# A change to a kernel

A Trainium2 kernel in raw Bass. Each change is traced through the code before it is run; then its result is given, and at the end why.

## The kernel

This version passes the check below. Parts that the changes do not touch are left out, as marked.

~~~python
import concourse.bass as bass
import concourse.mybir as mybir
from concourse.alu_op_type import AluOpType as ALU
from contextlib import ExitStack
F32, BF16, I32 = mybir.dt.float32, mybir.dt.bfloat16, mybir.dt.int32
ACT = mybir.ActivationFunctionType
AX = mybir.AxisListType
class Signal:
    def __init__(self, sem):
        self.sem, self.value = sem, 0
    def next(self, by=1):
        self.value += by
        return self.value
class Queue:
    def __init__(self):
        self.steps, self.reached = [], {}
    def wait(self, mark):
        if mark is None:
            return
        signal, value = mark
        if value > self.reached.get(signal, 0):
            self.reached[signal] = value
            self.steps.append(lambda e: e.wait_ge(signal.sem, value))
    def do(self, make, signal=None, by=1):
        if signal is None:
            self.steps.append(make)
            return None
        self.steps.append(lambda e: make(e).then_inc(signal.sem, by))
        return signal, signal.next(by)
    def play(self, engine):
        for step in self.steps:
            step(engine)
def cross_attention_pair(nc, x, xT, ctxT, mask, w0, w1, out):
    B, S, H = x.shape
    T = ctxT.shape[2]
    P = 128
    HD = 16
    NH = H // HD
    NKV = w0["Wk"].shape[1] // HD
    RANK = w0["AqT"].shape[0]
    LORA = 32.0 / RANK
    KT = H // P
    QT = S // P
    GH = 4
    UB = NH // GH
    L0 = B * UB
    UNITS = 2 * L0
    TT = 124
    NT = -(-T // TT)
    CT = 4
    CW = CT * TT
    NC = -(-T // CW)
    MW = -(-T // 4)
    NM = -(-T // MW)
    ROWS = QT * GH
    CHUNKS = ROWS * NM
    KPARTS = (0, 1, 2, 0, 1, 0)
    MROW = 6 * HD
    KMAX, KEXP = MROW + 1, MROW + 3
    VW = HD + 1
    VCOLS = 8 * VW + 15
    NEG = -1.0e30
    SCALE = HD ** -0.5
    EPS = 1e-5
    LEAD = 10
    LAG = 2
    def tile(i):
        return i * TT, min(TT, T - i * TT)
    ctx = ExitStack()
    with ctx:
        def sb(name, shape, dt=F32):
            return ctx.enter_context(nc.sbuf_tensor(name, shape, dt))
        def sig(name):
            return Signal(ctx.enter_context(nc.semaphore(name)))
        ctx_sb = sb("ctx_sb", [P, KT, T])
        k_stack = sb("k_stack", [KEXP, 12, T], BF16)
        k_parts = sb("k_parts", [P, 3, T], BF16)
        full = sb("full", [P, 2, CW])
        rest = sb("rest", [P, CW])
        v_sb = sb("v_sb", [P, 2, NT, VCOLS])
        p_sb = sb("p_sb", [P, 6, 512])
        wq = sb("wq", [P, KT, H])
        wo = sb("wo", [P, KT, H])
        wk0 = sb("wk0", [P, KT, NKV * HD])
        wv0 = sb("wv0", [P, KT, NKV * HD])
        wk1 = sb("wk1", [P, KT, H])
        wv1 = sb("wv1", [P, KT, H])
# ... lines 88 to 94 left out
        att_t = sb("att_t", [P, KT, S])
        row_bias = sb("row_bias", [P, 5, H])
        col_bias = sb("col_bias", [P, KT])
        ident = sb("ident", [P, P])
        ident16 = sb("ident16", [P, P], BF16)
        valid_rows = sb("valid_rows", [NT, B, TT])
        valid = sb("valid", [TT, B, NT])
        neg_row = sb("neg_row", [B, T], BF16)
# ... lines 103 to 108 left out
        lora_a = att_t[0:RANK, :, :].rearrange("p k s -> p (k s)")
        lora_b = att[0:RANK, :, :].rearrange("p q h -> p (q h)")
        mask_rows = p_sb[0:B, 0:4, :].rearrange("p a n -> p (a n)")[:, 0:T].bitcast(I32)
        mask_tiles = p_sb[0:NT, 4:6, :].rearrange("p a n -> p (a n)")[:, 0:B * TT].bitcast(I32)\
            .rearrange("p (b t) -> p b t", b=B)
        score_bank = [ctx.enter_context(nc.psum_tensor(f"score{i}", [P, 512], F32)) for i in range(3)]
        max_bank = [ctx.enter_context(nc.psum_tensor(f"max{i}", [P, 512], F32)) for i in range(2)]
        value_bank = ctx.enter_context(nc.psum_tensor("value", [P, 512], F32))
        QROWS = QT * 8
        work_bank = [ctx.enter_context(nc.psum_tensor(f"work{i}", [P, 512], F32)) for i in range(2)]
# ... lines 119 to 126 left out
        s_act = sig("s_act")
        s_dve = sig("s_dve")
        s_split = sig("s_split")
        s_ones = sig("s_ones")
        s_w = {n: sig(f"s_w_{n}") for n in ("lora_a", "lora_b", "wq", "wk0", "wv0", "wo", "wk1", "wv1",
                                            "wq1", "wo1", "rows", "cols", "mask", "x")}
        s_ctx = [sig(f"s_ctx{c}") for c in range(NC)]
        s_xt = [sig(f"s_xt{i}") for i in range(2)]
        s_kst = [sig(f"s_kst{i}") for i in range(3)]
        s_out = sig("s_out")
        pe, act, dve, pool, sp = Queue(), Queue(), Queue(), Queue(), Queue()
        def load(dst, src, signal):
            return sp.do(lambda e: e.dma_start(dst, src), signal, 16)
        work_free = [None, None]
        work_turn = [0]
        later = []
        filling = [False]
        def work():
            assert not filling[0]
            n = work_turn[0] % 2
            work_turn[0] += 1
            for entry in [x for x in later if x[0] == n]:
                later.remove(entry)
                entry[1]()
            pe.wait(work_free[n])
            return n, work_bank[n]
        def work16():
            n, _ = work()
            return n, work_bank16[n]
        def flush():
            while later:
                later.pop(0)[1]()
        def const(make):
            mark = pool.do(make, s_const)
            pool.wait(mark)
            return mark
        const(lambda e: e.memset(ident[:, :], 0.0))
        ident_done = const(lambda e: e.affine_select(
            out=ident[:, :], in_=ident[:, :], compare_op=ALU.not_equal, fill=1.0, base=0,
            pattern=[[-1, P]], channel_multiplier=1))
        tiles_zero = dve.do(lambda e: e.memset(mask_tiles, 0), s_dve)
        const(lambda e: e.memset(q_stack[MROW:KEXP, :, :, :], 1.0))
        for g in range(3):
            const(lambda e, g=g: e.memset(k_stack[MROW:KEXP, 4 * g:4 * g + 4, :], 1.0))
            stack_ones = const(lambda e, g=g: e.memset(k_stack[MROW:KMAX, 4 * g:4 * g + 4, :], 0.0))
        const(lambda e: e.memset(m_nat[:, :, :, :], 0.0))
        m_const = const(lambda e: e.memset(m_nat[:, :, :, 0:1], 1.0))
        ident16_done = const(lambda e: e.tensor_copy(ident16[:, :], ident[:, :]))
        for s in range(2):
            const(lambda e, s=s: e.memset(v_sb[:, s, :, 8 * VW:VCOLS], 0.0))
            v_const = const(lambda e, s=s: e.memset(v_sb[:, s, :, HD:8 * VW:VW], 1.0))
        def by_tile(w):
            return w.rearrange("(k p) n -> p k n", p=P)
        ctx_loaded = [None] * NC
        ctx_read = [None] * NC
        def load_ctx(b, c):
            lo, hi = c * CW, min(T, (c + 1) * CW)
            sp.wait(ctx_read[c])
            ctx_loaded[c] = load(ctx_sb[:, :, lo:hi], ctxT[b].rearrange("(k p) t -> p k t", p=P)[:, :, lo:hi],
                                 s_ctx[c])
        xt_ready = [None, None]
        xt_read = [None, None]
        def load_xt(b):
            s = b % 2
            sp.wait(xt_read[s])
            xt_ready[s] = load(xt_sb[:, s, :, :], xT[b].rearrange("(k p) s -> p k s", p=P), s_xt[s])
        offsets, widths = {}, {"k": NKV * HD, "v": NKV * HD, "q": H, "o": H}
        a_loaded = {}
        weights = {"k": (wk0, "Wk", "wk0"), "q": (wq, "Wq", "wq"), "v": (wv0, "Wv", "wv0"), "o": (wo, "Wo", "wo")}
        w_loaded, w_ready = {}, {}
        def load_w(name, dst, src):
            w_loaded[name] = load(dst[:, :, :], by_tile(src), s_w[name])
        lora_read = [None]
        def load_lora(n):
            sp.wait(lora_read[0])
            a = load(lora_a[:, 0:H], w0[f"A{n}T"], s_w["lora_a"])
            b = load(lora_b[:, 0:widths[n]], w0[f"B{n}"], s_w["lora_b"])
            a_loaded[n] = (a, b)
        def fold_lora(n):
            dst, _, name = weights[n]
            for mark in (*a_loaded[n], w_loaded[name]):
                pe.wait(mark)
                dve.wait(mark)
            for k in range(KT):
                i, bank = work()
                full_mark = pe.do(lambda e, k=k, bank=bank: e.matmul(
                    bank[:, 0:widths[n]], lora_a[:, k * P:(k + 1) * P], lora_b[:, 0:widths[n]],
                    start=True, stop=True), s_work)
                dve.wait(full_mark)
                work_free[i] = dve.do(lambda e, k=k, bank=bank: e.scalar_tensor_tensor(
                    out=dst[:, k, :], in0=bank[:, 0:widths[n]], scalar=LORA, in1=dst[:, k, :],
                    op0=ALU.mult, op1=ALU.add), s_dve)
                w_ready[name] = work_free[i]
            lora_read[0] = full_mark
        load_lora("k")
        load_w("wk0", wk0, w0["Wk"])
        load_ctx(0, 0)
        load_w("wq", wq, w0["Wq"])
        for c in range(1, NC):
            load_ctx(0, c)
        load_xt(0)
        load_w("wv0", wv0, w0["Wv"])
        sp.wait(tiles_zero)
        for b in range(B):
            load(mask_rows[b:b + 1, :], mask[b:b + 1, :], s_w["mask"])
            load(mask_tiles[0:NT - 1, b, :], mask[b, 0:(NT - 1) * TT].rearrange("(i t) -> i t", t=TT),
                 s_w["mask"])
            mask_loaded = load(mask_tiles[NT - 1:NT, b, 0:T - (NT - 1) * TT], mask[b:b + 1, (NT - 1) * TT:T],
                               s_w["mask"])
        dve.wait(mask_loaded)
        neg_done = dve.do(lambda e: e.tensor_scalar(neg_row[:, :], mask_rows, 0.0, NEG, ALU.is_equal,
                                                    ALU.mult), s_dve)
        valid_done = dve.do(lambda e: e.tensor_scalar(valid_rows[:, :, :], mask_tiles, 0.0, None,
                                                      ALU.not_equal), s_dve)
        p_free = [valid_done] * 6
        def turn_mask():
            i, bank = work()
            pe.wait(valid_done)
            pe.wait(ident_done)
            for b in range(B):
                mark = pe.do(lambda e, b=b: e.transpose(bank[0:TT, b * NT:(b + 1) * NT], valid_rows[:, b, :],
                                                        ident[0:NT, 0:NT]), s_work)
            dve.wait(mark)
            work_free[i] = dve.do(lambda e: e.tensor_copy(
                valid[:, :, :], bank[0:TT, 0:B * NT].rearrange("p (b i) -> p b i", b=B)), s_dve)
            return work_free[i]
        full_free = [None, None]
        split_turn = [0]
        def split(mark, bank, i, n, dst, bias, dst_free, done):
            s = split_turn[0] % 2
            split_turn[0] += 1
            act.wait(mark)
            act.wait(full_free[s])
            for m in dst_free:
                act.wait(m)
            act.do(lambda e: e.activation(full[:, s, 0:n], bank[:, 0:n], ACT.Identity, bias=bias), s_act)
            work_free[i] = act.do(lambda e: e.activation(dst[:, 0, :], bank[:, 0:n], ACT.Identity,
                                                         bias=bias), s_act)
            pool.wait(work_free[i])
            for m in dst_free:
                pool.wait(m)
            pool.wait((s_split, s_split.value))
            pool.do(lambda e: e.tensor_tensor(rest[:, 0:n], full[:, s, 0:n], dst[:, 0, :], ALU.subtract),
                    s_split)
            mid = pool.do(lambda e: e.tensor_tensor(dst[:, 1, :], full[:, s, 0:n], dst[:, 0, :],
                                                    ALU.subtract), s_split)
            pool.wait(mid)
            full_free[s] = pool.do(lambda e: e.tensor_tensor(dst[:, 2, :], rest[:, 0:n], dst[:, 1, :],
                                                             ALU.subtract), s_split)
            done(full_free[s])
        k_parts_ready = [None]
        k_parts_read = [None]
        v_ready = [None, None]
        v_read = [None, None]
        q_nat_ready = [None, None]
        q_nat_read = [None, None]
        def product(box, lhs, rhs, m, n, k, first_waits=(), off=0):
# ... lines 284 to 288 left out
            bank = box["bank"]
            make = lambda e: e.matmul(bank[0:m, off:off + n], lhs, rhs, start=(k == 0), stop=(k == KT - 1))
            return pe.do(make, s_work if k == KT - 1 else None)
        def k_tasks(layer, col):
            w = wk1 if layer else wk0
            tasks = []
            for c in range(NC):
                lo, hi = c * CW, min(T, (c + 1) * CW)
                box = {}
                for k in range(KT):
                    def task(c=c, k=k, lo=lo, hi=hi, box=box):
                        mark = product(box, w[:, k, col * P:(col + 1) * P], ctx_sb[:, k, lo:hi], P, hi - lo, k,
                                       (ctx_loaded[c], w_loaded["wk1"] if layer else w_ready["wk0"]))
                        if k == KT - 1:
                            ctx_read[c] = mark
                            bias = col_bias[:, col:col + 1] if layer else 0.0
                            def reader():
                                if layer:
                                    act.wait(w_loaded["cols"])
                                split(mark, box["bank"], box["i"], hi - lo, k_parts[:, :, lo:hi], bias,
                                      (k_parts_read[0],), lambda m: k_parts_ready.__setitem__(0, m))
                            later.append((box["i"], reader))
                    tasks.append(task)
            return tasks
        def q_tasks(layer, b, pair):
            tasks = []
            box, slot, col = {}, pair % 2, pair % (UB // 2)
            for q in range(QT):
                for k in range(KT):
                    def task(q=q, k=k):
                        if q:
                            filling[0] = k < KT - 1
                            pe.wait(xt_ready[b % 2])
                        lhs, rhs = xt_sb[:, b % 2, k, q * P:(q + 1) * P], wq[:, k, col * P:(col + 1) * P]
                        if q == 0:
                            product(box, lhs, rhs, P, P, k,
                                    (xt_ready[b % 2], w_loaded["wq1"] if layer else w_ready["wq"]))
                            filling[0] = True
                            return
                        bank = box["bank"]
                        mark = pe.do(lambda e: e.matmul(bank[:, q * P:(q + 1) * P], lhs, rhs, start=(k == 0),
                                                        stop=(k == KT - 1)), s_work if k == KT - 1 else None)
                        if k == KT - 1:
                            xt_read[b % 2] = mark
                            later.append((box["i"], lambda: split_q(layer, mark, box, slot, col)))
                    tasks.append(task)
            return tasks
        def split_q(layer, mark, box, slot, col):
# ... lines 337 to 352 left out
            def times(v, r):
                return v.rearrange("p n (o d) -> p n o d", o=1).broadcast_to([P, QROWS, r, HD])
# ... lines 355 to 360 left out
            mid = pool.do(lambda e: e.tensor_tensor(dst[:, :, 3:5, :], times(one, 2), dst[:, :, 0:2, :],
                                                    ALU.subtract), s_split)
            pool.wait(mid)
            full_free[s] = q_nat_ready[slot] = pool.do(lambda e: e.tensor_tensor(
                dst[:, :, 5, :], left, dst[:, :, 3, :], ALU.subtract), s_split)
        def v_tasks(layer, b, col, slot):
            w = wv1 if layer else wv0
            tasks = []
            if layer:
                def ones_task():
                    pool.wait(v_read[slot])
                    pool.wait(valid_t)
                    pool.wait(v_const)
                    ones = pool.do(lambda e: e.tensor_copy(
                        v_sb[0:TT, slot, :, HD:8 * VW:VW],
                        valid[:, b, :].rearrange("p (i o) -> p i o", o=1).broadcast_to([TT, NT, 8])), s_ones)
                    v_ones[slot] = ones
                tasks.append(ones_task)
            for i in range(NT):
                t0, tn = tile(i)
                c = i // CT
                box = {}
                for k in range(KT):
                    def task(i=i, k=k, t0=t0, tn=tn, c=c, box=box):
                        mark = product(box, ctx_sb[:, k, t0:t0 + tn], w[:, k, col * P:(col + 1) * P], tn, P, k,
                                       (ctx_loaded[c], w_loaded["wv1"] if layer else w_ready["wv0"]))
                        if k == KT - 1:
                            ctx_read[c] = mark
                            def reader():
                                act.wait(mark)
                                act.wait(v_read[slot])
                                act.wait(v_const)
                                dst = v_sb[0:tn, slot, i, 0:8 * VW].rearrange("p (h e) -> p h e", e=VW)
                                src = box["bank"][0:tn, 0:P].rearrange("p (h d) -> p h d", d=HD)
                                if layer:
                                    act.wait(valid_t)
                                    make = lambda e: e.activation(dst[:, :, 0:HD], src, ACT.Copy,
                                                                  scale=valid[0:tn, b, i:i + 1])
                                else:
                                    make = lambda e: e.activation(dst[:, :, 0:HD], src, ACT.Copy)
                                work_free[box["i"]] = v_ready[slot] = act.do(make, s_act)
                            later.append((box["i"], reader))
                    tasks.append(task)
            return tasks
        v_ones = [v_const, v_const]
        x_ready = [None] * (B * QT)
# ... lines 407 to 409 left out
                def task(q=q):
                    i, bank = work()
                    pe.wait(x_ready[b * QT + q])
                    for k in range(KT):
                        mark = pe.do(lambda e, k=k: e.transpose(
                            bank[:, k * P:(k + 1) * P], x_sb[:, b * QT + q, k * P:(k + 1) * P], ident[:, :]),
                            s_work if k == KT - 1 else None)
                    def reader():
                        act.wait(mark)
                        act.wait(xt_read[b % 2])
                        work_free[i] = xt_ready[b % 2] = act.do(lambda e: e.activation(
                            xt_sb[:, b % 2, :, q * P:(q + 1) * P],
                            bank[:, :].rearrange("p (k s) -> p k s", k=KT), ACT.Copy), s_act)
                    later.append((i, reader))
                tasks.append(task)
            return tasks
        k_slot_ready = [None] * 3
        k_slot_read = [None] * 3
# ... lines 428 to 432 left out
        def k_place(u):
            if u < L0:
                return (u // 4) % 3, u % 4
            return (L0 // 4 + u - L0) % 3, 0
        def stack(u):
            g, _ = k_place(u)
            if u >= L0 or u % 4 == 0:
                half = 64 * (u % 2 if u >= L0 else (u // 4) % 2)
                sp.wait(k_parts_ready[0])
                sp.wait(stack_ones)
                for mark in k_slot_read[g] or ():
                    sp.wait(mark)
                for r, part in enumerate(KPARTS):
                    for h in range(4):
                        mark = load(k_stack[r * HD:(r + 1) * HD, 4 * g + h, :],
                                    k_parts[half + h * HD:half + (h + 1) * HD, part, :], s_kst[g])
                k_parts_read[0] = mark
                if u >= L0:
                    b = (u - L0) // UB
                    sp.wait(neg_done)
                    mark = load(k_stack[MROW:KMAX, 4 * g:4 * g + 4, :],
                                neg_row[b:b + 1, :].rearrange("o (a t) -> o a t", a=1)
                                .broadcast_to([1, 4, T]), s_kst[g])
                    k_parts_read[0] = mark
                k_slot_ready[g] = mark
        def turn_q(u):
            i, bank16 = work16()
            s, slot = u % 3, u // 2 % 2
            pe.wait(q_nat_ready[slot])
            pe.wait(ident16_done)
            for h in range(GH):
                for q in range(QT):
                    last = h == GH - 1 and q == QT - 1
                    mark = pe.do(lambda e, h=h, q=q: e.transpose(
                        bank16[0:MROW, (h * QT + q) * P:(h * QT + q + 1) * P],
                        q_nat[:, slot, q * 8 + GH * (u % 2) + h, :], ident16[:, :]), s_work if last else None)
            q_nat_read[slot] = mark
            def reader():
                dve.wait(mark)
                for m in q_slot_read[s] or ():
                    dve.wait(m)
                work_free[i] = q_slot_ready[s] = dve.do(lambda e: e.tensor_copy(
                    q_stack[0:MROW, s, :, :].rearrange("d h q -> d (h q)"), bank16[0:MROW, :]), s_dve)
                q_unit[s] = u
            later.append((i, reader))
# ... lines 478 to 481 left out
        def max_chunk():
            n = max_turn[0]
            u, at = n // CHUNKS, n % CHUNKS
            if u >= UNITS:
                return
            max_turn[0] += 1
            row, c = at // NM, at % NM
            h, q = row // QT, row % QT
            g, first = k_place(u)
            head = 4 * g + (first if u < L0 else h)
            lo, hi = c * MW, min(T, (c + 1) * MW)
            pe.wait(max_free[n % 2])
            pe.wait(k_slot_ready[g])
            pe.wait(q_slot_ready[u % 3])
            assert q_unit[u % 3] == u
            bank = max_bank[n % 2]
            mark = pe.do(lambda e: e.matmul(bank[:, 0:hi - lo], q_stack[0:KMAX, u % 3, h, q * P:(q + 1) * P],
                                            k_stack[0:KMAX, head, lo:hi], start=True, stop=True), s_rows)
            dve.wait(mark)
            max_free[n % 2] = dve.do(lambda e: e.tensor_reduce(
                chunk_max[:, u % 2, row, c:c + 1], bank[:, 0:hi - lo], AX.X, ALU.max), s_chunk)
            if at == CHUNKS - 1:
                max_done[u % 3] = mark
                dve.wait(max_free[n % 2])
                dve.wait(m_nat_read[u % 2])
                neg = dve.do(lambda e: e.tensor_reduce(neg_max[:, u % 2, :], chunk_max[:, u % 2, :, :], AX.X,
                                                       ALU.max, negate=True), s_dve)
                dve.wait(neg)
                dve.wait(m_const)
                high = dve.do(lambda e: e.tensor_copy(m_nat[:, u % 2, :, 1], neg_max[:, u % 2, :]), s_dve)
                dve.wait(high)
                low = dve.do(lambda e: e.tensor_tensor(m_nat[:, u % 2, :, 2], neg_max[:, u % 2, :],
                                                       m_nat[:, u % 2, :, 1], ALU.subtract), s_dve)
                turns.append(lambda: max_rows(u, low))
        turns = []
        def turn_all():
            while turns and not filling[0]:
                turns.pop(0)()
        def max_rows(u, low):
            i, bank16 = work16()
            pe.wait(low)
            for row in range(ROWS):
                mark = pe.do(lambda e, row=row: e.transpose(
                    bank16[MROW:MROW + 32, row * P:(row + 1) * P], m_nat[:, u % 2, row, :], ident16[:, :],
                    tile_position=(0, MROW)), s_work if row == ROWS - 1 else None)
            m_nat_read[u % 2] = mark
            s = u % 3
            def reader():
                dve.wait(mark)
                for m in q_slot_read[s] or ():
                    dve.wait(m)
                dve.wait(max_done[s])
                work_free[i] = m_slot_ready[s] = dve.do(lambda e: e.tensor_copy(
                    q_stack[MROW:KEXP, s, :, :].rearrange("d h q -> d (h q)"), bank16[MROW:KEXP, :]), s_dve)
                m_unit[s] = u
            later.append((i, reader))
# ... lines 538 to 596 left out
        o_read = [None, None]
        recip_turn = [0]
        att_ready = [None]
        att_read = [None]
        def finish(u, done):
            s = u % 2
            dve.wait(done)
            dve.wait(o_read[s])
            value_free[0] = dve.do(lambda e: e.tensor_copy(o_sb[:, s, :], value_bank[:, 0:S]), s_dve)
            copied = value_free[0]
            h0 = GH * (u % UB)
            def turn():
# ... lines 609 to 615 left out
                def reader():
                    dve.wait(mark)
                    dve.wait(att_read[0])
                    inv = dve.do(lambda e: e.reciprocal(recip[:, s, :, :], view[:, :, :, HD]), s_dve)
                    dve.wait(inv)
                    for q in range(QT):
                        m = dve.do(lambda e, q=q: e.tensor_tensor(
                            att[:, q, h0 * HD:(h0 + GH) * HD].rearrange("p (h d) -> p h d", h=GH),
                            view[:, q, :, 0:HD],
                            recip[:, s, q, :].rearrange("p (h o) -> p h o", o=1).broadcast_to([P, GH, HD]),
                            ALU.mult), s_dve)
                    work_free[i] = att_ready[0] = m
                later.append((i, reader))
            turns.append(turn)
        att_t_ready = [None] * QT
        att_t_read = [None]
        def out_tasks(layer, b):
            tasks = []
            ready = [None]
            def first():
                ready[0] = att_ready[0]
                if layer:
                    dve.wait(att_ready[0])
                    dve.wait(w_loaded["rows"])
                    for q in range(QT):
                        ready[0] = dve.do(lambda e, q=q: e.tensor_tensor(
                            att[:, q, :], att[:, q, :], row_bias[:, 0, :], ALU.add), s_dve)
            tasks.append(first)
            for q in range(QT):
                def task(q=q):
                    i, bank = work()
                    pe.wait(ready[0])
                    for k in range(KT):
                        mark = pe.do(lambda e, k=k: e.transpose(
                            bank[:, k * P:(k + 1) * P], att[:, q, k * P:(k + 1) * P], ident[:, :]),
                            s_work if k == KT - 1 else None)
                    att_read[0] = mark
                    def reader():
                        act.wait(mark)
                        act.wait(att_t_read[0])
                        work_free[i] = att_t_ready[q] = act.do(lambda e: e.activation(
                            att_t[:, :, q * P:(q + 1) * P], bank[:, :].rearrange("p (k s) -> p k s", k=KT),
                            ACT.Copy), s_act)
                    later.append((i, reader))
                tasks.append(task)
            for q in range(QT):
                box = {}
                for k in range(KT):
                    def task(q=q, k=k, box=box):
                        mark = product(box, att_t[:, k, q * P:(q + 1) * P], wo[:, k, :], P, H, k,
                                       (att_t_ready[q], w_loaded["wo1"] if layer else w_ready["wo"]))
                        if k < KT - 1:
                            return
                        wo_read[0] = mark
                        if q == QT - 1:
                            att_t_read[0] = mark
                        later.append((box["i"], lambda: (norm if layer else add)(b, q, mark, box)))
                    tasks.append(task)
            return tasks
# ... lines 675 to 684 left out
            def step(make):
                m = dve.do(make, s_dve)
                dve.wait(m)
                return m
# ... lines 689 to 704 left out
        def run(tasks):
            for t in tasks:
                t()
            flush()
        fold_lora("k")
        run(k_tasks(0, 0))
        load_lora("q")
        fold_lora("q")
        run(q_tasks(0, 0, 0))
        stack(0)
        run(q_tasks(0, 0, 1))
        turn_q(0)
        turn_q(1)
        flush()
        load_lora("v")
        fold_lora("v")
        valid_t = turn_mask()
        load_w("wo", wo, w0["Wo"])
        load_lora("o")
        load_w("wk1", wk1, w1["Wk"])
# ... lines 725 to 731 left out
        for n in range(CHUNKS + LEAD):
            max_chunk()
            if n < len(v0):
                v0[n]()
            turn_all()
        flush()
        for t in v0[CHUNKS + LEAD:]:
            t()
        fold_lora("o")
        flush()
        def after_value(u):
            tasks = []
            if u % UB == 0 and u > 0:
                b = u // UB - 1
                tasks += out_tasks(b // B, b % B)
            v = u + 2
            if v % 2 == 0 and L0 <= v < UNITS:
                b = (v - L0) // UB
                vt = v_tasks(1, b, v % UB // 2, v // 2 % 2)
                tasks += vt
                if v % UB == UB - 2 and b + 1 < B:
                    for c in range(NC):
                        tasks.append(lambda c=c: load_ctx(b + 1, c))
            return tasks
        def window(u):
            tasks = []
            if u == L0 + 1:
                def task():
                    sp.wait(wo_read[0])
                    load_w("wo1", wo, w1["Wo"])
                tasks.append(task)
            if u < L0 - UB:
                b = u // UB + 1
                at = u % UB
                vt, kt = v_tasks(0, b, 0, b % 2), k_tasks(0, 0)
                if at == 0:
                    for c in range(NC):
                        tasks.append(lambda c=c: load_ctx(b, c))
# ... lines 770 to 773 left out
                elif at < 6:
                    n = KT * -(-len(kt) // (3 * KT))
                    tasks += kq_parts.setdefault(b, kt)[(at - 3) * n:(at - 2) * n]
            if u == L0 - 6:
                for c in range(NC):
                    tasks.append(lambda c=c: load_ctx(0, c))
            v = u + 3
            if v % 2 == 0 and 4 <= v < UNITS:
                layer, b = v // L0, v % L0 // UB
                if layer:
                    tasks += k_tasks(1, v % UB // 2)
                tasks += q_tasks(layer, b, v // 2)
                if v == L0 - 2:
                    def task():
                        sp.wait(xt_read[(B - 1) % 2])
                        load_w("wq1", wq, w1["Wq"])
# ... lines 790 to 795 left out
        for u in range(UNITS):
# ... lines 797 to 799 left out
            ran = 0
            base = max_turn[0]
            for i in range(NT):
                if i == LAG:
                    while filling[0]:
                        tasks[ran]()
                        ran += 1
                    if u + 2 < UNITS:
                        turn_q(u + 2)
                    tasks[ran:ran] = after_value(u)
                goal = base + CHUNKS * (i + 1) // NT
                scores(u, i, 0)
                flush()
# ... lines 813 to 817 left out
                while ran < mid:
                    tasks[ran]()
                    ran += 1
                    turn_all()
                if max_turn[0] < goal and max_turn[0] < UNITS * CHUNKS:
                    max_chunk()
                waiting.append((u, i))
                if len(waiting) > LAG:
                    values(*waiting.pop(0))
                while ran < upto:
                    tasks[ran]()
                    ran += 1
                    turn_all()
                while max_turn[0] < goal and max_turn[0] < UNITS * CHUNKS:
                    max_chunk()
                while turns:
                    if filling[0]:
                        tasks[ran]()
                        ran += 1
                    turn_all()
                flush()
        while waiting:
            values(*waiting.pop(0))
        turn_all()
        flush()
        run(out_tasks(1, B - 1))
        sp.wait((s_out, s_out.value))
        block = ctx.enter_context(nc.Block())
        block.sync(lambda e: sp.play(e))
        block.tensor(lambda e: pe.play(e))
# ... lines 848 to 850 left out
def kernel(**inputs):
# ... lines 852 to 855 left out
    H = a["x"].shape[2]
# ... lines 857 to 872 left out
    t = {k: nc.dram_tensor(k, v.shape, mybir.dt.from_np(v.dtype), kind="ExternalInput").ap()
         for k, v in arrays.items()}
    out = nc.dram_tensor("out", a["x"].shape, F32, kind="ExternalOutput").ap()
    w0 = {k[3:]: v for k, v in t.items() if k.startswith("l0_")}
# ... lines 877 to 880 left out
~~~

## The check

Each version is built for the chip and then run in the instruction-level simulator with its race detector on. The run must end, and the outputs must be finite and agree with the reference within bounds. A version can fail by a data race, a semaphore race, a deadlock, NaN or inf, wrong values, a read of memory that it has not written, or a refusal by the build. The simulator fills memory that was never written with NaN and refuses most reads of bytes that still belong to an earlier tile. The race detector takes semaphore waits and drains, with what follows from them, as order. Queue order serves between TensorE's matmuls and transposes, except in the row-tile case below; on another engine it does not order a compute instruction's write after an earlier compute instruction's read, whatever the distance. It also counts as data races, when nothing orders them, two engines on one PSUM bank and 32-partition quadrant, reads included; two matmuls from different row tiles of one tiling mode into one bank and quadrant; and two Pool instructions in which different Q7 cores both read or both write the same 16 partitions, the cores being counted from each operand's start partition. A wait on an engine's compute instruction covers its earlier compute instructions. Most reads of SBUF or PSUM bytes last written under another tensor's name are refused, padding included.

## Change 1, to the kernel above

~~~diff
--- before.py
+++ after.py
@@ -73,8 +73,9 @@
         def sig(name):
             return Signal(ctx.enter_context(nc.semaphore(name)))
         ctx_sb = sb("ctx_sb", [P, KT, T])
-        k_stack = sb("k_stack", [KEXP, 12, T], BF16)
-        k_parts = sb("k_parts", [P, 3, T], BF16)
+        k_flat = sb("k_flat", [KEXP, 12 * T], BF16)
+        k_stack = k_flat[:, :].rearrange("p (h t) -> p h t", t=T)
+        k_parts = sb("k_parts", [P, 2, 3, CW], BF16)
         full = sb("full", [P, 2, CW])
         rest = sb("rest", [P, CW])
         v_sb = sb("v_sb", [P, 2, NT, VCOLS])
@@ -95,6 +96,7 @@
         att_t = sb("att_t", [P, KT, S])
         row_bias = sb("row_bias", [P, 5, H])
         col_bias = sb("col_bias", [P, KT])
+        k_dram = nc.dram_tensor("k_dram", [2, 3, P, T], BF16, kind="Internal").ap()
         ident = sb("ident", [P, P])
         ident16 = sb("ident16", [P, P], BF16)
         valid_rows = sb("valid_rows", [NT, B, TT])
@@ -128,10 +130,11 @@
         s_dve = sig("s_dve")
         s_split = sig("s_split")
         s_ones = sig("s_ones")
-        s_w = {n: sig(f"s_w_{n}") for n in ("lora_a", "lora_b", "wq", "wk0", "wv0", "wo", "wk1", "wv1",
+        s_w = {n: sig(f"s_w_{n}") for n in ("lora_a0", "lora_b0", "lora_a1", "lora_b1", "wq", "wk0", "wv0", "wo", "wk1", "wv1",
                                             "wq1", "wo1", "rows", "cols", "mask", "x")}
         s_ctx = [sig(f"s_ctx{c}") for c in range(NC)]
         s_xt = [sig(f"s_xt{i}") for i in range(2)]
+        s_kdw = [sig(f"s_kdw{i}") for i in range(2)]
         s_kst = [sig(f"s_kst{i}") for i in range(3)]
         s_out = sig("s_out")
         pe, act, dve, pool, sp = Queue(), Queue(), Queue(), Queue(), Queue()
@@ -164,17 +167,20 @@
         ident_done = const(lambda e: e.affine_select(
             out=ident[:, :], in_=ident[:, :], compare_op=ALU.not_equal, fill=1.0, base=0,
             pattern=[[-1, P]], channel_multiplier=1))
-        tiles_zero = dve.do(lambda e: e.memset(mask_tiles, 0), s_dve)
         const(lambda e: e.memset(q_stack[MROW:KEXP, :, :, :], 1.0))
-        for g in range(3):
-            const(lambda e, g=g: e.memset(k_stack[MROW:KEXP, 4 * g:4 * g + 4, :], 1.0))
-            stack_ones = const(lambda e, g=g: e.memset(k_stack[MROW:KMAX, 4 * g:4 * g + 4, :], 0.0))
         const(lambda e: e.memset(m_nat[:, :, :, :], 0.0))
         m_const = const(lambda e: e.memset(m_nat[:, :, :, 0:1], 1.0))
         ident16_done = const(lambda e: e.tensor_copy(ident16[:, :], ident[:, :]))
         for s in range(2):
             const(lambda e, s=s: e.memset(v_sb[:, s, :, 8 * VW:VCOLS], 0.0))
             v_const = const(lambda e, s=s: e.memset(v_sb[:, s, :, HD:8 * VW:VW], 1.0))
+        ONE_ONE = 0x3F803F80
+        stack_ones = [None] * 3
+        def constant_rows(g):
+            rows = k_flat[:, 4 * g * T:4 * (g + 1) * T].bitcast(I32)
+            ones = dve.do(lambda e: e.memset(rows[MROW:KEXP, :], ONE_ONE), s_dve)
+            dve.wait(ones)
+            stack_ones[g] = dve.do(lambda e: e.memset(rows[MROW:KMAX, :], 0), s_dve)
         def by_tile(w):
             return w.rearrange("(k p) n -> p k n", p=P)
         ctx_loaded = [None] * NC
@@ -196,36 +202,42 @@
         w_loaded, w_ready = {}, {}
         def load_w(name, dst, src):
             w_loaded[name] = load(dst[:, :, :], by_tile(src), s_w[name])
-        lora_read = [None]
+        lora_read = [None, None]
+        lora_slot = {"k": 0, "q": 1, "v": 0, "o": 1}
         def load_lora(n):
-            sp.wait(lora_read[0])
-            a = load(lora_a[:, 0:H], w0[f"A{n}T"], s_w["lora_a"])
-            b = load(lora_b[:, 0:widths[n]], w0[f"B{n}"], s_w["lora_b"])
+            s = lora_slot[n]
+            sp.wait(lora_read[s])
+            a = load(lora_a[:, s * H:(s + 1) * H], w0[f"A{n}T"], s_w[f"lora_a{s}"])
+            b = load(lora_b[:, s * H:s * H + widths[n]], w0[f"B{n}"], s_w[f"lora_b{s}"])
             a_loaded[n] = (a, b)
         def fold_lora(n):
             dst, _, name = weights[n]
+            s = lora_slot[n]
             for mark in (*a_loaded[n], w_loaded[name]):
                 pe.wait(mark)
                 dve.wait(mark)
             for k in range(KT):
                 i, bank = work()
                 full_mark = pe.do(lambda e, k=k, bank=bank: e.matmul(
-                    bank[:, 0:widths[n]], lora_a[:, k * P:(k + 1) * P], lora_b[:, 0:widths[n]],
+                    bank[:, 0:widths[n]], lora_a[:, s * H + k * P:s * H + (k + 1) * P],
+                    lora_b[:, s * H:s * H + widths[n]],
                     start=True, stop=True), s_work)
                 dve.wait(full_mark)
                 work_free[i] = dve.do(lambda e, k=k, bank=bank: e.scalar_tensor_tensor(
                     out=dst[:, k, :], in0=bank[:, 0:widths[n]], scalar=LORA, in1=dst[:, k, :],
                     op0=ALU.mult, op1=ALU.add), s_dve)
                 w_ready[name] = work_free[i]
-            lora_read[0] = full_mark
+            lora_read[s] = full_mark
         load_lora("k")
         load_w("wk0", wk0, w0["Wk"])
         load_ctx(0, 0)
+        load_lora("q")
         load_w("wq", wq, w0["Wq"])
+        load_xt(0)
         for c in range(1, NC):
             load_ctx(0, c)
-        load_xt(0)
         load_w("wv0", wv0, w0["Wv"])
+        tiles_zero = dve.do(lambda e: e.memset(mask_tiles, 0), s_dve)
         sp.wait(tiles_zero)
         for b in range(B):
             load(mask_rows[b:b + 1, :], mask[b:b + 1, :], s_w["mask"])
@@ -233,15 +245,19 @@
                  s_w["mask"])
             mask_loaded = load(mask_tiles[NT - 1:NT, b, 0:T - (NT - 1) * TT], mask[b:b + 1, (NT - 1) * TT:T],
                                s_w["mask"])
-        dve.wait(mask_loaded)
-        neg_done = dve.do(lambda e: e.tensor_scalar(neg_row[:, :], mask_rows, 0.0, NEG, ALU.is_equal,
-                                                    ALU.mult), s_dve)
-        valid_done = dve.do(lambda e: e.tensor_scalar(valid_rows[:, :, :], mask_tiles, 0.0, None,
-                                                      ALU.not_equal), s_dve)
-        p_free = [valid_done] * 6
+        masks = {}
+        def read_mask():
+            dve.wait(mask_loaded)
+            masks["neg"] = dve.do(lambda e: e.tensor_scalar(neg_row[:, :], mask_rows, 0.0, NEG, ALU.is_equal,
+                                                            ALU.mult), s_dve)
+            masks["rows"] = dve.do(lambda e: e.tensor_scalar(valid_rows[:, :, :], mask_tiles, 0.0, None,
+                                                             ALU.not_equal), s_dve)
+            for n in range(6):
+                p_free[n] = masks["rows"]
+        p_free = [None] * 6
         def turn_mask():
             i, bank = work()
-            pe.wait(valid_done)
+            pe.wait(masks["rows"])
             pe.wait(ident_done)
             for b in range(B):
                 mark = pe.do(lambda e, b=b: e.transpose(bank[0:TT, b * NT:(b + 1) * NT], valid_rows[:, b, :],
@@ -252,19 +268,18 @@
             return work_free[i]
         full_free = [None, None]
         split_turn = [0]
-        def split(mark, bank, i, n, dst, bias, dst_free, done):
+        def split(mark, bank, i, n, dst, bias, dst_free):
             s = split_turn[0] % 2
             split_turn[0] += 1
             act.wait(mark)
             act.wait(full_free[s])
-            for m in dst_free:
-                act.wait(m)
-            act.do(lambda e: e.activation(full[:, s, 0:n], bank[:, 0:n], ACT.Identity, bias=bias), s_act)
-            work_free[i] = act.do(lambda e: e.activation(dst[:, 0, :], bank[:, 0:n], ACT.Identity,
+            act.wait(dst_free)
+            work_free[i] = act.do(lambda e: e.activation(full[:, s, 0:n], bank[:, 0:n], ACT.Identity,
                                                          bias=bias), s_act)
-            pool.wait(work_free[i])
-            for m in dst_free:
-                pool.wait(m)
+            act.wait(work_free[i])
+            high = act.do(lambda e: e.activation(dst[:, 0, :], full[:, s, 0:n], ACT.Copy), s_act)
+            pool.wait(high)
+            pool.wait(dst_free)
             pool.wait((s_split, s_split.value))
             pool.do(lambda e: e.tensor_tensor(rest[:, 0:n], full[:, s, 0:n], dst[:, 0, :], ALU.subtract),
                     s_split)
@@ -273,9 +288,11 @@
             pool.wait(mid)
             full_free[s] = pool.do(lambda e: e.tensor_tensor(dst[:, 2, :], rest[:, 0:n], dst[:, 1, :],
                                                              ALU.subtract), s_split)
-            done(full_free[s])
-        k_parts_ready = [None]
-        k_parts_read = [None]
+            return full_free[s]
+        part_turn = [0]
+        k_parts_read = [None, None]
+        k_dram_ready = [None, None]
+        k_dram_read = [[], []]
         v_ready = [None, None]
         v_read = [None, None]
         q_nat_ready = [None, None]
@@ -289,7 +306,7 @@
             bank = box["bank"]
             make = lambda e: e.matmul(bank[0:m, off:off + n], lhs, rhs, start=(k == 0), stop=(k == KT - 1))
             return pe.do(make, s_work if k == KT - 1 else None)
-        def k_tasks(layer, col):
+        def k_tasks(layer, col, group):
             w = wk1 if layer else wk0
             tasks = []
             for c in range(NC):
@@ -305,8 +322,17 @@
                             def reader():
                                 if layer:
                                     act.wait(w_loaded["cols"])
-                                split(mark, box["bank"], box["i"], hi - lo, k_parts[:, :, lo:hi], bias,
-                                      (k_parts_read[0],), lambda m: k_parts_ready.__setitem__(0, m))
+                                s = part_turn[0] % 2
+                                part_turn[0] += 1
+                                parts = split(mark, box["bank"], box["i"], hi - lo, k_parts[:, s, :, 0:hi - lo],
+                                              bias, k_parts_read[s])
+                                sp.wait(parts)
+                                for m in k_dram_read[group % 2]:
+                                    sp.wait(m)
+                                k_parts_read[s] = load(
+                                    k_dram[group % 2, :, :, lo:hi].rearrange("a p t -> p a t"),
+                                    k_parts[:, s, :, 0:hi - lo], s_kdw[s])
+                                k_dram_ready[group % 2] = list(k_parts_read)
                             later.append((box["i"], reader))
                     tasks.append(task)
             return tasks
@@ -363,7 +389,7 @@
             pool.wait(mid)
             full_free[s] = q_nat_ready[slot] = pool.do(lambda e: e.tensor_tensor(
                 dst[:, :, 5, :], left, dst[:, :, 3, :], ALU.subtract), s_split)
-        def v_tasks(layer, b, col, slot):
+        def v_tasks(layer, b, col, slot, after=None):
             w = wv1 if layer else wv0
             tasks = []
             if layer:
@@ -400,6 +426,8 @@
                                     make = lambda e: e.activation(dst[:, :, 0:HD], src, ACT.Copy)
                                 work_free[box["i"]] = v_ready[slot] = act.do(make, s_act)
                             later.append((box["i"], reader))
+                            if after is not None and (i % CT == CT - 1 or i == NT - 1):
+                                load_ctx(after, c)
                     tasks.append(task)
             return tasks
         v_ones = [v_const, v_const]
@@ -436,25 +464,27 @@
             return (L0 // 4 + u - L0) % 3, 0
         def stack(u):
             g, _ = k_place(u)
-            if u >= L0 or u % 4 == 0:
-                half = 64 * (u % 2 if u >= L0 else (u // 4) % 2)
-                sp.wait(k_parts_ready[0])
-                sp.wait(stack_ones)
-                for mark in k_slot_read[g] or ():
-                    sp.wait(mark)
-                for r, part in enumerate(KPARTS):
-                    for h in range(4):
-                        mark = load(k_stack[r * HD:(r + 1) * HD, 4 * g + h, :],
-                                    k_parts[half + h * HD:half + (h + 1) * HD, part, :], s_kst[g])
-                k_parts_read[0] = mark
-                if u >= L0:
-                    b = (u - L0) // UB
-                    sp.wait(neg_done)
-                    mark = load(k_stack[MROW:KMAX, 4 * g:4 * g + 4, :],
-                                neg_row[b:b + 1, :].rearrange("o (a t) -> o a t", a=1)
-                                .broadcast_to([1, 4, T]), s_kst[g])
-                    k_parts_read[0] = mark
-                k_slot_ready[g] = mark
+            if u < L0 and u % 4:
+                return
+            group, half = (u // 2, u % 2) if u >= L0 else (u // UB, u // 4 % 2)
+            group, half = group % 2, half * 4 * HD
+            for mark in k_dram_ready[group]:
+                sp.wait(mark)
+            for mark in k_slot_read[g] or ():
+                sp.wait(mark)
+            for r, part in enumerate(KPARTS):
+                mark = load(k_stack[r * HD:(r + 1) * HD, 4 * g:4 * g + 4, :],
+                            k_dram[group, part, half:half + 4 * HD, :].rearrange("(h d) t -> d h t", h=4),
+                            s_kst[g])
+            if u >= L0:
+                b = (u - L0) // UB
+                sp.wait(masks["neg"])
+                sp.wait(stack_ones[g])
+                mark = load(k_stack[MROW:KMAX, 4 * g:4 * g + 4, :],
+                            neg_row[b:b + 1, :].rearrange("o (a t) -> o a t", a=1).broadcast_to([1, 4, T]),
+                            s_kst[g])
+            k_dram_read[group] = k_dram_read[group][-1:] + [mark]
+            k_slot_ready[g] = mark
         def turn_q(u):
             i, bank16 = work16()
             s, slot = u % 3, u // 2 % 2
@@ -492,6 +522,7 @@
             lo, hi = c * MW, min(T, (c + 1) * MW)
             pe.wait(max_free[n % 2])
             pe.wait(k_slot_ready[g])
+            pe.wait(stack_ones[g])
             pe.wait(q_slot_ready[u % 3])
             assert q_unit[u % 3] == u
             bank = max_bank[n % 2]
@@ -512,11 +543,12 @@
                 dve.wait(high)
                 low = dve.do(lambda e: e.tensor_tensor(m_nat[:, u % 2, :, 2], neg_max[:, u % 2, :],
                                                        m_nat[:, u % 2, :, 1], ALU.subtract), s_dve)
-                turns.append(lambda: max_rows(u, low))
+                turns.append((step_now[0], lambda: max_rows(u, low)))
+        step_now = [0]
         turns = []
-        def turn_all():
-            while turns and not filling[0]:
-                turns.pop(0)()
+        def turn_all(now=0):
+            while turns and not filling[0] and turns[0][0] < now:
+                turns.pop(0)[1]()
         def max_rows(u, low):
             i, bank16 = work16()
             pe.wait(low)
@@ -597,6 +629,7 @@
         o_read = [None, None]
         recip_turn = [0]
         att_ready = [None]
+        att_unit = [None]
         att_read = [None]
         def finish(u, done):
             s = u % 2
@@ -625,8 +658,9 @@
                             recip[:, s, q, :].rearrange("p (h o) -> p h o", o=1).broadcast_to([P, GH, HD]),
                             ALU.mult), s_dve)
                     work_free[i] = att_ready[0] = m
+                    att_unit[0] = u
                 later.append((i, reader))
-            turns.append(turn)
+            turns.append((step_now[0], turn))
         att_t_ready = [None] * QT
         att_t_read = [None]
         def out_tasks(layer, b):
@@ -707,10 +741,12 @@
                 t()
             flush()
         fold_lora("k")
-        run(k_tasks(0, 0))
-        load_lora("q")
+        constant_rows(0)
+        first_k = k_tasks(0, 0, 0)
+        run(first_k[:KT])
         fold_lora("q")
         run(q_tasks(0, 0, 0))
+        run(first_k[KT:])
         stack(0)
         run(q_tasks(0, 0, 1))
         turn_q(0)
@@ -718,6 +754,7 @@
         flush()
         load_lora("v")
         fold_lora("v")
+        read_mask()
         valid_t = turn_mask()
         load_w("wo", wo, w0["Wo"])
         load_lora("o")
@@ -733,7 +770,7 @@
             max_chunk()
             if n < len(v0):
                 v0[n]()
-            turn_all()
+            turn_all(1)
         flush()
         for t in v0[CHUNKS + LEAD:]:
             t()
@@ -747,11 +784,8 @@
             v = u + 2
             if v % 2 == 0 and L0 <= v < UNITS:
                 b = (v - L0) // UB
-                vt = v_tasks(1, b, v % UB // 2, v // 2 % 2)
-                tasks += vt
-                if v % UB == UB - 2 and b + 1 < B:
-                    for c in range(NC):
-                        tasks.append(lambda c=c: load_ctx(b + 1, c))
+                last = v % UB == UB - 2 and b + 1 < B
+                tasks += v_tasks(1, b, v % UB // 2, v // 2 % 2, b + 1 if last else None)
             return tasks
         def window(u):
             tasks = []
@@ -763,7 +797,7 @@
             if u < L0 - UB:
                 b = u // UB + 1
                 at = u % UB
-                vt, kt = v_tasks(0, b, 0, b % 2), k_tasks(0, 0)
+                vt, kt = v_tasks(0, b, 0, b % 2), k_tasks(0, 0, b)
                 if at == 0:
                     for c in range(NC):
                         tasks.append(lambda c=c: load_ctx(b, c))
@@ -774,6 +808,8 @@
                 elif at < 6:
                     n = KT * -(-len(kt) // (3 * KT))
                     tasks += kq_parts.setdefault(b, kt)[(at - 3) * n:(at - 2) * n]
+            if u < 2:
+                tasks.append(lambda: constant_rows(u + 1))
             if u == L0 - 6:
                 for c in range(NC):
                     tasks.append(lambda c=c: load_ctx(0, c))
@@ -781,7 +817,7 @@
             if v % 2 == 0 and 4 <= v < UNITS:
                 layer, b = v // L0, v % L0 // UB
                 if layer:
-                    tasks += k_tasks(1, v % UB // 2)
+                    tasks += k_tasks(1, v % UB // 2, v // 2)
                 tasks += q_tasks(layer, b, v // 2)
                 if v == L0 - 2:
                     def task():
@@ -800,13 +836,15 @@
             ran = 0
             base = max_turn[0]
             for i in range(NT):
-                if i == LAG:
+                if i in (LAG, LAG + 2):
                     while filling[0]:
                         tasks[ran]()
                         ran += 1
-                    if u + 2 < UNITS:
+                    if i == LAG and u + 2 < UNITS:
                         turn_q(u + 2)
-                    tasks[ran:ran] = after_value(u)
+                    if i == LAG + 2:
+                        assert not u or att_unit[0] == u - 1
+                        tasks[ran:ran] = after_value(u)
                 goal = base + CHUNKS * (i + 1) // NT
                 scores(u, i, 0)
                 flush()
@@ -818,7 +856,7 @@
                 while ran < mid:
                     tasks[ran]()
                     ran += 1
-                    turn_all()
+                    turn_all(step_now[0])
                 if max_turn[0] < goal and max_turn[0] < UNITS * CHUNKS:
                     max_chunk()
                 waiting.append((u, i))
@@ -827,20 +865,23 @@
                 while ran < upto:
                     tasks[ran]()
                     ran += 1
-                    turn_all()
+                    turn_all(step_now[0])
                 while max_turn[0] < goal and max_turn[0] < UNITS * CHUNKS:
                     max_chunk()
-                while turns:
+                while turns and turns[0][0] < step_now[0]:
                     if filling[0]:
                         tasks[ran]()
                         ran += 1
-                    turn_all()
+                    turn_all(step_now[0])
+                step_now[0] += 1
                 flush()
         while waiting:
             values(*waiting.pop(0))
-        turn_all()
+        turn_all(step_now[0] + 1)
         flush()
         run(out_tasks(1, B - 1))
+        for s in s_kdw:
+            sp.wait((s, s.value))
         sp.wait((s_out, s_out.value))
         block = ctx.enter_context(nc.Block())
         block.sync(lambda e: sp.play(e))
~~~

### Trace

1. Hunks in order:
- `k_stack` becomes a view of `k_flat`, and `k_parts` becomes `[P, 2, 3, CW]`.
- `k_dram` `[2, 3, P, T]` is new DRAM scratch.
- Semaphores: lora pairs per slot, and `s_kdw[0..1]`.
- Pool memsets of k rows 96..98 become DVE `constant_rows(g)`, through an I32 view.
- Lora staging gets two slots; the loads of q and xt move earlier.
- Mask reads move into `read_mask`, filling `masks` and `p_free`.
- `split` reads PSUM once, then rounds from `full`.
- `k_tasks` stores chunks to `k_dram`; `stack` loads from it.
- `v_tasks` takes `after` and issues `load_ctx` per chunk.
- `max_chunk` waits on `stack_ones[g]`.
- `turns` hold step numbers; `after_value` moves to `LAG + 2`, with an assert.
- The prologue is reordered; `constant_rows(1)` and `(2)` run in windows 0 and 1; final waits on `s_kdw` are added.

2. Sizes. The readers view a 512-column bank as KT blocks of P, so KT=4 and H=512. The 1024-column bf16 bank holds GH*QT*P, so QT=2 and S=256. Then UB=8, ROWS=8. MW is `-(-T // 4)` and must fit 512; NM=4 and CHUNKS=32 follow from the division by 4. `lora_a` holds KT*S=1024 columns and `lora_b` QT*H=1024; slot 1 takes 512..1023 of each. Both fit. `k_parts` costs 2*3*496*2=5952 bytes per partition against 6T before; growth at most is small, and for T near 2048 it shrinks.

3. Does `0x3F803F80` survive a DVE memset? The Trainium skill's VectorE page says integers go through fp32, exact only below 2^24 in general. This constant spans 30 bits but its low 7 are zero, leaving 23 significant bits, so it is exact in fp32. Each half is 0x3F80, bf16 1.0. Columns 4gT start at byte 8gT, a multiple of 4, and 4T bf16 form 2T words. Rows 96..98 get ones, then `dve.wait(ones)` precedes the zeroing of row 96. SBUF output, start partition 96. Legal.

4. Are those rows written before PE reads them? `constant_rows(0)` is built before any `max_chunk`. Group 1 is first used at u=4 and group 2 at u=8; their memsets are built in windows 0 and 1. Max work runs 42 chunks ahead, so unit 4 begins during unit 2. `pe.wait(stack_ones[g])` covers the max matmuls, and score matmuls for the same unit follow them on PE, after that wait. The body of `scores` is left out. For layer 1, `sp.wait(stack_ones[g])` and `k_slot_read[g]` precede the overwrite of row 96. Closed.

5. Lora slots. k and v share slot 0, q and o slot 1. `load_lora("v")` waits `lora_read[0]`, the last k matmul. Could DVE still be waiting for `lora_a0` at 16 when v brings it to 32? That last k matmul reused a bank whose `work_free` is a DVE mark placed after DVE's own wait, so the old wait has passed. The same holds for o after q. No semaphore race. `att` and `att_t` get real data only after `fold_lora("o")`, with DVE having waited its full marks.

6. Mask. `tiles_zero` is still a DVE mark that SP waits before the mask DMAs. `read_mask` waits `mask_loaded`, the total of the `mask` semaphore at the last load. Then `valid_rows` is written, and `turn_mask` waits `masks["rows"]`. `p_free` is filled in place before the first unit; `scores`, which uses it, is left out. `masks["neg"]` exists before any stack with u >= L0.

7. `split`. ACT writes `full[s]` from the bank; `work_free[i]` is that mark, and it is now the only bank reader, so freeing it there is right. ACT reads `full` again: a same-engine read after write, closed by `act.wait(work_free[i])`. Pool waits `high`, which covers both. `rest` is rewritten only after `pool.wait((s_split, s_split.value))`; `dst[:,2]` follows `pool.wait(mid)`. `full_free[s]` is the last Pool mark, and the next use of the slot waits on it. All operands start at partition 0, so each Q7 core keeps its own partitions. Pool touches no PSUM.

8. `k_parts` slots. Chunk 0 uses slot 0 (store to 16), chunk 1 slot 1, chunk 2 slot 0 (store to 32). Before chunk 2 writes, ACT and Pool wait `k_parts_read[0]`=16. `sp.wait(parts)` before store 2 implies that store 0 completed, so one semaphore never has two DMAs in flight. The skill's DMA page warns of exactly that sharing; the chain avoids it.

9. `k_dram` read after write. Queue order between DMAs gives nothing for a read after a write, per the same page. `stack` waits every entry of `k_dram_ready[group]`, a copy of both slots' latest marks. As each slot is serial, both cover all NC chunks of all three parts, columns 0..T. For unit 0, `run(first_k[:KT])` is exactly chunk 0, and `run(first_k[KT:])` flushes the rest before `stack(0)`. Later `stack` calls lie in left-out lines.

10. `k_dram` write after read. Layer 0: batch b writes group b%2, read by stacks 8b and 8b+4, halves 0 and 64. Layer 1: pair v//2 is read by stacks v and v+1. Each group has two readers per writing, and `k_dram_read[group][-1:] + [mark]` keeps the last two. Both are waited on before a store. At the transition L0/2=4B is even, so group 0; for odd B the last layer-0 group is also 0, and its two marks remain in the list. Closed.

11. `stack` shapes: destination 16 partitions x 4 x T, source `(h d) t -> d h t` likewise. Partition 16h+d of the half is head h, dim d, as before. Six loads (seven in layer 1) accumulate on `s_kst[g]`, and the last total is waited for. The next loads on g come after `k_slot_read[g]`.

12. `load_ctx(after, c)`. It comes after tiles 4c..4c+3 of the last value column, with `ctx_read[c]` just set. Does any K product for the old batch follow? For v=8b+6 the values run at u=v-2, the K products ran at window v-3, and window v-2 has odd v+1, so no K tasks. The next batch's K begins at the following unit and waits the new `ctx_loaded`. Right data.

13. The delayed turns. In unit u, `values(u-1, NT-1)` pops at i=1, and `finish` tags its turn with that step. At i=2 the tag is below `step_now`; the inner while clears `filling`, the turn runs, and flush sets `att_unit`=u-1. The assert at i=4 holds. `max_rows` for u+1 arises after 22 more chunks, about two thirds into unit u, so one step later is still before unit u+1. In the prologue `turn_all(1)` exceeds tag 0; at the end `turn_all(step_now[0] + 1)` drains the last finish before `out_tasks`.

14. Deadlock? Each printed wait takes a mark already built, so the build order is a valid execution order for all queues. SP now waits on Pool chunks, but only ones built earlier.

15. Forecast. No fault is found in the printed lines. The riskiest new access is the `k_dram` round trip with its two groups; `for mark in k_dram_ready[group]: sp.wait(mark)` and `for m in k_dram_read[group % 2]: sp.wait(m)` close both directions. What remains is the left-out placement of `stack` and uses of renamed marks. A pass is expected.

Verdict before the run: it passes the check (chance of passing: 84 in 100).

### Result

The version passed the check.

## Why change 1 passed

A near version produced NaN or inf:

~~~text
NonfiniteError: work1 has 7168 nan elements, 10.9375%
~~~

From that version to this one (the hunks that bear on the fault; 15 others are left out):

~~~diff
--- before.py
+++ after.py
@@ -614,4 +630,5 @@
         recip_turn = [0]
         att_ready = [None]
+        att_unit = [None]
         att_read = [None]
         def finish(u, done):
@@ -642,4 +659,5 @@
                             ALU.mult), s_dve)
                     work_free[i] = att_ready[0] = m
+                    att_unit[0] = u
                 later.append((i, reader))
             turns.append((step_now[0], turn))
@@ -814,11 +837,13 @@
             base = max_turn[0]
             for i in range(NT):
-                if i == LAG:
+                if i in (LAG, LAG + 2):
                     while filling[0]:
                         tasks[ran]()
                         ran += 1
-                    if u + 2 < UNITS:
+                    if i == LAG and u + 2 < UNITS:
                         turn_q(u + 2)
-                    tasks[ran:ran] = after_value(u)
+                    if i == LAG + 2:
+                        assert not u or att_unit[0] == u - 1
+                        tasks[ran:ran] = after_value(u)
                 goal = base + CHUNKS * (i + 1) // NT
                 scores(u, i, 0)
~~~

The weakest place is the new delay on `turns`. `finish(u - 1)` is called when `values` pops the last tile at i=1, and tags its turn with that step. The turn can run only once `step_now[0]` is larger, at i=2, and its reader, which writes `att`, is issued later still. `out_tasks` takes `ready[0] = att_ready[0]` as its first task. The version inserts `after_value(u)` at `i == LAG + 2`, and `assert not u or att_unit[0] == u - 1` checks while building that the reader has been issued.

The near version inserted it at `i == LAG`. `first()` then took the mark of the unit before, and at least the q=0 transpose could read `att` before the last unit's GH*HD = 64 columns were written. For the first batch these are unwritten, except where `lora_b` staging lay.

The message fits: 7168 = 64 x 112, a transposed block of 64 columns by 112 unwritten partitions, if staging covered 16 partitions. `RANK` is not printed, so this pair is likely, not shown. The deciding rule comes from the code: a mark is captured when the task runs, so its producer must be built first. That unwritten memory is NaN is the checker's rule. The near version's other differences, such as `constant_rows` and the lora slots, do not by themselves explain a read of unwritten columns of `att`.

The trace in hindsight. The forecast was right. Step 13 decided it: `finish` tagged at i=1, turn and flush at i=2, assert at i=4. Its numbers recount: 22 chunks left of unit 1 after 42, and 23 significant bits in `0x3F803F80`. Step 15 ranks the `k_dram` round trip as riskiest, while the near run failed at the `att` hand-over of step 13. Steps 4, 6 and 9 rest partly on left-out lines of `scores` and on later `stack` calls, and step 13 on where `values` calls `finish`. The pass settles those doubts for the simulator; it settles nothing about the chip.

To carry over. When a change delays queued work whose result is handed on by a mark captured at build time, check that every task reading the mark, as `first()` reads `att_ready[0]`, runs after the producer's reader has been issued.
